# A change to a kernel

A Trainium2 kernel in raw Bass. Each change is traced through the code before it is run; then its result is given, and at the end why.

## The inputs

From the reference program:

~~~python
kernel_name = 'mk_gnn_preln_d4_gnn_r8_c3aec7'
~~~

The reference program's inputs, by name, type and shape:

~~~text
x: float32 [1250, 512]
src: int32 [20000]
dst: int32 [20000]
edge_type_2: int32 [20000]
node_vec1: float32 [1250, 1]
L0_gnn_f_w1: float32 [64, 16]
L0_gnn_f_b1: float32 [16]
L0_gnn_f_w2: float32 [16, 16]
L0_gnn_f_b2: float32 [16]
L0_gnn_s1_w: float32 [4, 16, 512]
L0_gnn_s1_b: float32 [4, 512]
L0_gnn_b1_w: float32 [4, 16, 512]
L0_gnn_b1_b: float32 [4, 512]
L0_gnn_wq: float32 [4, 512, 512]
L0_gnn_bq: float32 [4, 512]
L0_gnn_wk: float32 [4, 512, 512]
L0_gnn_bk: float32 [4, 512]
L0_gnn_wv: float32 [4, 512, 512]
L0_gnn_bv: float32 [4, 512]
L0_gnn_wo: float32 [4, 512, 512]
L0_gnn_bo: float32 [4, 512]
L0_gnn_s2_w: float32 [4, 16, 512]
L0_gnn_s2_b: float32 [4, 512]
L0_gnn_b2_w: float32 [4, 16, 512]
L0_gnn_b2_b: float32 [4, 512]
L0_gnn_m_w1: float32 [4, 512, 512]
L0_gnn_m_b1: float32 [4, 512]
L0_gnn_m_w2: float32 [4, 512, 512]
L0_gnn_m_b2: float32 [4, 512]
L1_gnn_wc: float32 [512, 512]
L1_gnn_wn: float32 [512, 512]
L1_gnn_bias: float32 [512]
L2_gnn_basis1: float32 [30, 512, 512]
L2_gnn_att1: float32 [2, 30]
L2_gnn_gate_w1: float32 [2, 512, 1]
L2_gnn_root1: float32 [512, 512]
L2_gnn_bias1: float32 [512]
L2_gnn_basis2: float32 [30, 512, 512]
L2_gnn_att2: float32 [2, 30]
L2_gnn_gate_w2: float32 [2, 512, 1]
L2_gnn_root2: float32 [512, 512]
L2_gnn_bias2: float32 [512]
L3_gnn_label: int32 [1]
L3_gnn_W1_l: float32 [512, 512]
L3_gnn_W1_r: float32 [512, 512]
L3_gnn_b1: float32 [512]
L3_gnn_W2_l: float32 [512, 512]
L3_gnn_W2_r: float32 [512, 512]
L3_gnn_b2: float32 [512]
~~~

## The kernel

This version passes the check below. Parts that the changes do not touch are left out, as marked.

~~~python
from contextlib import ExitStack
import numpy as np
import concourse.bass as bass
from concourse import mybir
F32, F32R, F16, BF16 = mybir.dt.float32, mybir.dt.float32r, mybir.dt.float16, mybir.dt.bfloat16
I32 = mybir.dt.int32
ALU, ACT, AX = mybir.AluOpType, mybir.ActivationFunctionType, mybir.AxisListType
N, D, E = 1250, 512, 20000
P = 125
T = N // P
KD = D // 128
HEADS, BLOCKS, BASES = 4, 4, 30
DH = D // HEADS
COND, FREQS = 16, 32
# ... lines 15 to 20 stand in the diff
QUARTER = 314
HALF = 2 * QUARTER
HALVES = (0, N - HALF)
COLS = ((0, 418), (418, 416), (834, 416))
WIDE = ((0, 512), (512, 512), (1024, 226))
EPS = 1e-5
BIG = 1.0e30
# ... lines 28 to 31 left out
        self.slot, self.full, self.reuse, self.emptied = slot, full, reuse, emptied
# ... lines 33 to 98 left out
        self.n, self.slot, self.kind, self.h, self.j, self.before = n, n % 2, kind, h, j, before
def plan_scores():
    out, last = [], [None, None]
    def add(kind, h, j):
        s = Score(len(out), kind, h, j, last[len(out) % 2])
        last[s.slot] = s
# ... lines 105 to 116 left out
def build(nc, a, out):
    stack = ExitStack()
    with stack:
        def sem(name):
            return stack.enter_context(nc.semaphore(name))
# ... lines 122 to 128 stand in the diff
        big = sb("big", [128, T * D], F32)
# ... lines 130 to 136 stand in the diff
        mv = sb("mv", [P, T, 2], F32)
        var = sb("var", [P, T], F32)
        rstd = sb("rstd", [P, T], F32)
        nmr = sb("nmr", [P, T], F32)
        mhalf = sb("mhalf", [P, T], F32)
# ... lines 142 to 147 stand in the diff
        def in_quarters(rows):
            return rows.rearrange("p (b n) -> p b n", n=QUARTER)
        def lin_ps(job, parts, n, c0=0):
            return ps[0:parts, 3072 + 512 * job.slot + c0:3072 + 512 * job.slot + c0 + n]
# ... lines 152 to 155 left out
        def scale_ps(t):
            return ps[0:P, (t % 2) * 1024:(t % 2) * 1024 + D]
        def turn_ps(t):
            return ps[:, (t % 2) * 1024 + 512:(t % 2) * 1024 + 1024].rearrange("p (k n) -> p k n", k=KD)
        lin_full = sem("lin_full")
# ... lines 161 to 167 stand in the diff
        slot_hot_ready = sem("slot_hot_ready")
        row_hot_ready = sem("row_hot_ready")
        edge_placed = sem("edge_placed")
        carry_ready = sem("carry_ready")
        onehot_ready = sem("onehot_ready")
# ... lines 173 to 185 stand in the diff
        silu_ready = sem("silu_ready")
        zexp_ready = sem("zexp_ready")
# ... lines 188 to 211 left out
        xbias_done = sem("xbias_done")
        out_done = sem("out_done")
# ... lines 214 to 220 stand in the diff
        fb1 = sk("fb1", [COND, 1], F32)
        fb2 = sk("fb2", [128, 1], F32)
        freq = sk("freq", [2 * FREQS, 1], F32)
        quarter = sk("quarter", [2 * FREQS, 1], F32)
# ... lines 225 to 229 left out
        zexp = hidT[0:COND, 1, :]
        silu = hidT[0:COND, 2, :]
# ... lines 232 to 246 stand in the diff
        etyp = sa("etyp", [P, EC], I32)
# ... lines 248 to 254 stand in the diff
        src1 = sa("src1", [P, EC], F32)
        dst1 = sa("dst1", [P, EC], F32)
        cnt = sa("cnt", [P, BUCKETS], F32)
# ... lines 258 to 262 left out
        base = sa("base", [P, BUCKETS], F32)
# ... lines 264 to 268 left out
        ic = sa("ic", [P, EC], I32)
        slot_row = sa("slot_row", [P, EC], F32)
        slot_col = sa("slot_col", [P, EC], F32)
        gi = sa("gi", [128, GROUPS + 1], F32)
# ... lines 273 to 281 stand in the diff
        sl = sb_in(att)
        qk_hi = sl("qk_hi", [128, 2, 2, N], F32R)
        qk_lo = sl("qk_lo", [128, 2, 2, N], F32R)
        prob = sl("prob", [P, 3, HALF], F32)
        pacc = sl("pacc", [P, N], F32)
        oT = sl("oT", [128, N], F32)
        xn = pacc[:, 0:2 * D].rearrange("p (s d) -> p s d", d=D)
# ... lines 289 to 302 stand in the diff
        so = sb_in(post)
        pieces = so("pieces", [P, 2, T, D], F32R)
        counts_r = so("counts_r", [P, 2, T, P], F32R)
        ct2 = so("ct2", [P, T, N], F16)
        agg = so("agg", [P, T, D], F32)
        ring = [so(f"basis{s}", [128, D], F32) for s in range(3)]
        py = so("py", [P, 2, D], F32)
        att_w = big[:, KD * N:KD * N + 4 * BASES].rearrange("p (a r b) -> p a r b", a=2, r=2)
# ... lines 311 to 314 left out
        post.close()
        mixed = [[big[:, r * KD * D:(r + 1) * KD * D].rearrange("p (k n) -> p k n", n=D) for r in range(2)],
                 [w[0], w[1]]]
        post_in = sem("post_in")
# ... lines 319 to 324 stand in the diff
        row_ready = sem("row_ready")
        first_piece = sem("first_piece")
# ... lines 327 to 338 left out
        def _(sp):
            for dst_, name in ((esrc, "src"), (edst, "dst"), (etyp, "edge_type_2")):
                sp.dma_start(dst_[:], a[name].rearrange("(p c) -> p c", c=EC)).then_inc(edges_in, 16)
            sp.dma_start(x[:], a["x"].rearrange("(t p) d -> p t d", p=P)).then_inc(pre_in, 16)
            for dst_, name in ((fw1, "L0_gnn_f_w1"), (fw2, "fw2_stack"), (fb1, "f_b1"), (fb2, "fb2_stack")):
# ... lines 344 to 360 stand in the diff
            sp.dma_start(stage, a["cw1"][0]).then_inc(stage_in, 16)
            with sp.Fori(0, BLOCKS) as i:
# ... lines 363 to 371 left out
                sp.wait_ge(lin_full, g["v"][-1].full)
                load(0, "wo", i)
                sp.wait_ge(lin_full, g["proj"][HEADS - 1][-1].full)
                load(1, "m_w1", i)
                load(2, "m_w2", i)
                sp.wait_ge(lin_full, g["out"][HEADS - 1][-1].full)
# ... lines 378 to 380 left out
                sp.wait_ge(lin_full, g["up"][-1].full)
                load(1, "wq", i + 1)
                sp.wait_ge(lin_full, g["down"][-1].full)
# ... lines 384 to 392 left out
            sp.dma_start(big[:, KD * N:KD * N + 4 * BASES], a["att"].partition_broadcast(128)).then_inc(att_in, 16)
# ... lines 394 to 404 left out
            sp.wait_ge(out_done, 16 * T)
        @block.gpsimd
# ... lines 407 to 414 stand in the diff
            nc.gpsimd.memset(tri[:], 1.0)
            nc.gpsimd.memset(ones_sq[:], 1.0)
            nc.gpsimd.memset(ident[:], 0.0)
            nc.gpsimd.memset(ident16[:], 0.0)
            nc.gpsimd.memset(mhalf[:], -0.5)
            nc.gpsimd.memset(ones_f[:], 1.0)
# ... lines 421 to 428 stand in the diff
            for half in range(2):
                rows = slice(half * FREQS, (half + 1) * FREQS)
                nc.gpsimd.drain()
                nc.gpsimd.iota(freq[rows, :], pattern=[[0, 1]], base=1, channel_multiplier=1,
                               allow_small_or_imprecise_dtypes=True)
                nc.gpsimd.memset(quarter[rows, :], 0.25 * half)
            nc.gpsimd.drain()
            nc.gpsimd.affine_select(out=tri[:], in_=tri[:], compare_op=ALU.is_gt, fill=0.0, base=0,
                                    pattern=[[1, P]], channel_multiplier=-1)
            nc.gpsimd.affine_select(out=ident[:], in_=ident[:], compare_op=ALU.not_equal, fill=1.0, base=0,
                                    pattern=[[-1, 128]], channel_multiplier=1)
# ... lines 440 to 458 stand in the diff
            def stack_matrices(ln, loads):
                pool.wait_ge(stage_in, loads)
                mine = cw[:, 2 * ln:2 * ln + 2, :]
                nc.gpsimd.tensor_tensor(mine, stage, zcol[:].unsqueeze(1).to_broadcast([128, 2, D]), ALU.add)
# ... lines 463 to 468 left out
            with pool.Fori(0, BLOCKS) as i:
                for half in range(2):
                    pool.wait_ge(var_ready, at(i, 2, 2 + half))
# ... lines 472 to 475 left out
                    pool.wait_ge(xn_ready, at(i, 2 * T, T * (half + 1)))
# ... lines 477 to 483 left out
                    for h in range(HEADS):
                        for j in range(2 * T):
                            n = h * 2 * T + j
                            c0 = HALF * (j // T)
                            nn = HALVES[j // T] + HALF - c0
# ... lines 489 to 492 left out
                            if j % T == 0:
                                nc.gpsimd.tensor_tensor(pacc[:, c0:c0 + nn], prob[:, n % 3, p0:p0 + nn],
                                                        zcol[0:P, :].to_broadcast([P, nn]), ALU.add).then_inc(psum_done, 1)
# ... lines 496 to 501 left out
            g = plan_post(walk)
# ... lines 503 to 509 stand in the diff
                nc.gpsimd.tensor_tensor(rstd[:], var[:], mhalf[:], ALU.pow).then_inc(rstd_ready, 1)
            def add_bias(rows, row, read):
                pool.wait_ge(row_ready, read)
                nc.gpsimd.tensor_tensor(x[:], x[:], rows[:, row:row + 1, :].to_broadcast([P, T, D]),
                                        ALU.add).then_inc(pbias_done, 1)
            def late_load(dst_, src_, job, signal):
                pool.wait_ge(lin_full, job.full)
                nc.gpsimd.dma_start(dst_, src_).then_inc(signal, 16)
            def matrix(name):
                return a[name].rearrange("(k p) n -> p k n", p=128)
            def count_rows(d):
# ... lines 521 to 532 stand in the diff
            pool.wait_ge(rows3_in, 32)
            add_bias(brow, 2, 4 * T)
            late_load(w[0][:], matrix("W2_r"), g["sage", 0][-1], pw_in)
        @block.vector
        def _(dve):
            V = nc.vector
            def statistics(count, summed=False):
# ... lines 540 to 549 left out
                V.scalar_tensor_tensor(out=nmr[:], in0=mv[:, :, 0], scalar=-1.0, in1=rstd[:],
                                       op0=ALU.mult, op1=ALU.mult).then_inc(norm_ready, 1)
# ... lines 552 to 558 stand in the diff
            V.drain()
            V.tensor_tensor(ge, key[:].unsqueeze(1).to_broadcast([P, BUCKETS + 1, EC]),
                            thr[:].unsqueeze(2).to_broadcast([P, BUCKETS + 1, EC]), ALU.is_ge)
# ... lines 562 to 573 left out
            dve.wait_ge(lin_full, jt.full)
            V.tensor_scalar(toti[:], lin_ps(jt, 128, BUCKETS), float(GROUP - 1), None,
                            ALU.add).then_inc(lin_empty[jt.slot], 1)
            V.tensor_copy(base[:], lin_ps(jb, P, BUCKETS)).then_inc(lin_empty[jb.slot], 1)
# ... lines 578 to 608 left out
            for c in range(EC):
# ... lines 610 to 613 left out
                V.tensor_scalar(slot_hot[:, c % 4, 1, :], col_iota[0:P, 0:SLOTS], slot_col[:, c:c + 1], dst1[:, c:c + 1],
                                ALU.is_equal, ALU.mult).then_inc(slot_hot_ready, 1)
            V.tensor_tensor(gcmp[:], egr[:].unsqueeze(1).to_broadcast([128, GROUPS + 1, BUCKETS]),
                            gi[:].unsqueeze(2).to_broadcast([128, GROUPS + 1, BUCKETS]), ALU.is_le)
# ... lines 618 to 629 stand in the diff
                dve.wait_ge(phase_ready, 16)
                V.tensor_scalar(turns, noise, freq[:], 1.0 / 16.0, ALU.mult, ALU.mult)
# ... lines 632 to 649 left out
            def cond_low(n):
                (c0, nn), job = COLS[n], cj[n]
                dve.wait_ge(cond_hi, n + 1)
                V.scalar_tensor_tensor(out=condS[64:128, c0:c0 + nn],
                                       in0=ps[64:128, 3072 + 512 * job.slot:3072 + 512 * job.slot + nn],
                                       scalar=fb2[64:128, :], in1=condS[64:128, c0:c0 + nn].bitcast(F32),
                                       op0=ALU.add, op1=ALU.subtract).then_inc(lin_empty[job.slot], 1)
            dve.wait_ge(edge_placed, EC)
# ... lines 658 to 689 stand in the diff
            V.tensor_copy(ident_r[:, 0:P], ident[0:P, 0:P])
# ... lines 691 to 693 left out
            with dve.Fori(0, BLOCKS) as i:
                walk.enter(i, LIN_PER_BLOCK)
                g = plan_block(walk)
                def scale_rows(ln):
                    for t in range(T):
# ... lines 699 to 703 left out
                        V.scalar_tensor_tensor(out=y[:, t % 2, :], in0=scale_ps(t), scalar=1.0, in1=xn[:, t % 2, :],
                                               op0=ALU.add, op1=ALU.mult).then_inc(scaled_ready, 1)
                statistics(at(i, 2, 2), True)
                scale_rows(0)
                def low_parts(h):
                    for n, job in enumerate(g["proj"][h]):
                        which, (c0, nn) = n // 3, COLS[n % 3]
                        dve.wait_ge(hi_ready, at(i, 6 * HEADS, 6 * h + n + 1))
                        V.scalar_tensor_tensor(out=qk_lo[:, h % 2, which, c0:c0 + nn], in0=lin_ps(job, 128, nn),
                                               scalar=bcol[:, which, h:h + 1],
                                               in1=qk_hi[:, h % 2, which, c0:c0 + nn].bitcast(F32),
                                               op0=ALU.add, op1=ALU.subtract).then_inc(lin_empty[job.slot], 1)
                def masked_max(h, j):
# ... lines 717 to 720 left out
                    V.tensor_tensor_reduce(out=score_ps(s.slot), in0=score_ps(s.slot), in1=in_quarters(mneg[:, t, c0:c0 + HALF]),
                                           scale=1.0, scalar=-BIG, op0=ALU.add, op1=ALU.max,
# ... lines 723 to 738 left out
                for h in range(HEADS):
                    for j in range(2 * T):
                        n = h * 2 * T + j
                        t, c0, nn = j % T, HALVES[j // T], HALF
# ... lines 743 to 778 left out
            def mix(n):
                for _ in range(2 * n):
# ... lines 781 to 784 left out
                    for r in range(2):
                        acc = mixed[layer][r][:, k, :]
                        scale = att_w[:, layer, r, b:b + 1]
# ... lines 788 to 868 left out
            for t in range(T):
                job = g["mean3", 0][t]
                dve.wait_ge(lin_full, job.full)
                V.scalar_tensor_tensor(out=agg[:, t, :], in0=lin_ps(job, P, D), scalar=per_node[:, t:t + 1],
                                       in1=brow[:, 0, :], op0=ALU.mult, op1=ALU.add).then_inc(lin_empty[job.slot], 1)
                V.drain()
                job = g["self3", 0][t]
                add_to(agg, t, job).then_inc(lin_empty[job.slot], 1)
# ... lines 877 to 887 left out
        def _(act):
            A = nc.scalar
# ... lines 890 to 892 left out
            cj = [walk.take() for _ in range(3)]
# ... lines 894 to 901 stand in the diff
                        A.activation(x[:, t, :], x[:, t, :], ACT.Relu, bias=nmr[:, t:t + 1], scale=rstd[:, t:t + 1]).then_inc(x0_ready, 1)
                    act.wait_ge(emb_ready, 1)
                    A.activation(emb, turns, ACT.Sin, scale=6.2831850)
                    A.drain().then_inc(emb_ready, 1)
                if g == PREP[1]:
                    for (c0, nn), job in zip(COLS, hj):
                        act.wait_ge(lin_full, job.full)
                        A.activation(z[:, c0:c0 + nn], lin_ps(job, COND, nn), ACT.Identity, bias=fb1[:]).then_inc(lin_empty[job.slot], 1)
                    A.drain()
                    A.activation(zexp, z, ACT.Exp, scale=-1.0).then_inc(zexp_ready, 1)
                if g in COND_AT:
                    (c0, nn), job = COLS[COND_AT.index(g)], cj[COND_AT.index(g)]
                    act.wait_ge(lin_full, job.full)
# ... lines 915 to 931 stand in the diff
                def norm(ln, count):
                    act.wait_ge(norm_ready, count)
                    for t in range(T + 1):
                        if t < T:
                            if t >= 2:
                                act.wait_ge(scaled_ready, at(i, 2 * T, ln * T + t - 1))
                            A.activation(xn[:, t % 2, :], x[:, t, :], ACT.Identity, bias=nmr[:, t:t + 1],
                                         scale=rstd[:, t:t + 1]).then_inc(xn_ready, 1)
                        if t:
                            act.wait_ge(turn_full, at(i, 2 * T, ln * T + t))
                            A.activation(yT[:, :, (t - 1) * P:t * P], turn_ps(t - 1)[:, :, 0:P], ACT.Copy).then_inc(turned_ready, 1)
                norm(0, at(i, 2, 2))
                act.wait_ge(blkc_in, at(i, 32, 32))
                def high_parts(h):
                    for n, job in enumerate(g["proj"][h]):
                        which, (c0, nn) = n // 3, COLS[n % 3]
                        act.wait_ge(lin_full, job.full)
                        A.activation(qk_hi[:, h % 2, which, c0:c0 + nn], lin_ps(job, 128, nn), ACT.Identity,
                                     bias=bcol[:, which, h:h + 1]).then_inc(hi_ready, 1)
                def max_row(h):
# ... lines 952 to 958 stand in the diff
                    act.wait_ge(pv_done, at(i, EXPS, h * 2 * T + (half + 1) * T))
                    if h == 0 and half == 0:
# ... lines 961 to 963 left out
                    A.activation(in_quarters(oT[:, HALVES[half]:HALVES[half] + HALF]), o_halves, ACT.Copy).then_inc(o_copied, 1)
# ... lines 965 to 967 left out
                for h in range(HEADS):
                    for j in range(2 * T):
# ... lines 970 to 974 left out
                        A.activation(in_quarters(prob[:, n % 3, :]), score_ps(s.slot), ACT.Exp, scale=DH ** -0.5).then_inc(exp_done, 1)
# ... lines 976 to 983 left out
                for n, job in enumerate(g["up"]):
                    k, (c0, nn) = n // 3, COLS[n % 3]
                    act.wait_ge(lin_full, job.full)
# ... lines 987 to 991 left out
            def turned(jobs, src_, func, to, ready=None, first=None, scaled=True):
                for t in range(T + 1):
                    if t < T:
# ... lines 995 to 998 left out
                        if scaled:
                            A.activation(py[:, t % 2, :], src_[:, t, :], func, bias=nmr[:, t:t + 1],
                                         scale=rstd[:, t:t + 1]).then_inc(row_ready, 1)
                        else:
                            A.activation(py[:, t % 2, :], src_[:, t, :], func).then_inc(row_ready, 1)
                    if t:
                        job = jobs[t - 1]
                        act.wait_ge(lin_full, job.full)
                        A.activation(to[:, :, (t - 1) * P:t * P],
                                     lin_ps(job, 128, KD * P).rearrange("p (k n) -> p k n", k=KD),
                                     ACT.Copy).then_inc(lin_empty[job.slot], 1)
            converted = []
            def convert_counts(counts, gathers, tiles):
                for t in tiles:
                    n = len(converted)
                    if n >= 2:
                        act.wait_ge(lin_full, converted[n - 2].full)
                    A.activation(counts_r[:, n % 2, :, :], counts[:, :, t * P:(t + 1) * P], ACT.Copy).then_inc(counts_ready, 1)
                    converted.append(gathers[t])
            def high_parts_and_counts(jobs, counts, gathers, scale=None):
                convert_counts(counts, gathers, range(2))
                for t, job in enumerate(jobs):
                    act.wait_ge(lin_full, job.full)
                    A.activation(pieces[:, 0, t, :], lin_ps(job, P, D), ACT.Copy,
                                 scale=1.0 if scale is None else scale(t)).then_inc(first_piece, 1)
                convert_counts(counts, gathers, range(2, T))
            def gate_logits(layer):
                job = g["gate", layer]
                act.wait_ge(lin_full, job.full)
                A.activation(gate[:].rearrange("p t r -> p (t r)"), lin_ps(job, P, 2 * T), ACT.Exp,
                             scale=-1.0).then_inc(lin_empty[job.slot], 1)
                A.drain().then_inc(gate_exp, 1)
                act.wait_ge(gate_ready, layer + 1)
            act.wait_ge(norm_ready, 10)
            turned(g["norm1"], x, ACT.Relu, yT)
            high_parts_and_counts(g["beta1"], ct, g["mean1"])
# ... lines 1035 to 1042 stand in the diff
            gate_logits(1)
            for r, counts in ((0, ct), (1, ct2)):
# ... lines 1045 to 1051 stand in the diff
        @block.tensor
        def _(pe):
            mm = nc.tensor.matmul
            walk = Walk()
            def reuse(job):
# ... lines 1057 to 1063 stand in the diff
            hj = [walk.take() for _ in range(3)]
            cj = [walk.take() for _ in range(3)]
            for c in range(EC):
                pe.wait_ge(row_hot_ready, c + 1)
                pe.wait_ge(slot_hot_ready, c + 1)
                mm(o_ps[:, 0:2 * SLOTS], row_hot[:, c % 4, :], slot_hot[:, c % 4, :, :].rearrange("p a s -> p (a s)"),
                   start=(c == 0), stop=(c == EC - 1)).then_inc(edge_placed, 1)
            for g in range(GROUPS):
                if g >= 2:
                    pe.wait_ge(run_ready, g - 1)
                for j in range(STEPS):
# ... lines 1075 to 1081 stand in the diff
                    pe.wait_ge(carry_ready, g)
                    pe.wait_ge(run_ready, g)
                    for c0, nn in WIDE:
                        last = mm(ps[0:P, (g % 2) * 1536 + c0:(g % 2) * 1536 + c0 + nn], carry[:, g % 2, :],
                                  run[:, (g - 1) % RUNS, c0:c0 + nn], start=False, stop=True)
                    last.then_inc(group_full, 1)
                if g == PREP[1]:
                    pe.wait_ge(pre_in, 80)
                    pe.wait_ge(emb_ready, 2)
                    for (c0, nn), job in zip(COLS, hj):
                        reuse(job)
                        mm(lin_ps(job, COND, nn), fw1[:], emb[:, c0:c0 + nn], start=True, stop=True).then_inc(lin_full, 1)
                if g in COND_AT:
# ... lines 1095 to 1097 left out
                    mm(lin_ps(job, 128, nn), fw2[:], silu[:, c0:c0 + nn], start=True, stop=True).then_inc(lin_full, 1)
            pe.wait_ge(run_ready, GROUPS)
            for s in range(T):
# ... lines 1101 to 1103 left out
                for t in range(T):
# ... lines 1105 to 1107 left out
                    last = nc.tensor.transpose(dst_ps[:, c0:c0 + P], ct[:, t, s * P:(s + 1) * P], ident16[:])
                last.then_inc(crow_ps_full, 1)
            pe.wait_ge(crow_copied, T)
            def row_product(job, lhs, t, weight):
                reuse(job)
                for k in range(KD):
                    last = mm(lin_ps(job, P, D), lhs[:, k, t * P:(t + 1) * P], weight[:, k, :],
                              start=(k == 0), stop=(k == KD - 1))
                last.then_inc(lin_full, 1)
            def col_product(job, lhs, chunk, weight, m):
                c0, nn = COLS[chunk]
                reuse(job)
                for k in range(KD):
                    last = mm(lin_ps(job, 128, nn), weight[:, k, m * 128:(m + 1) * 128], lhs[:, k, c0:c0 + nn],
                              start=(k == 0), stop=(k == KD - 1))
                last.then_inc(lin_full, 1)
            with pe.Fori(0, BLOCKS) as i:
# ... lines 1125 to 1127 left out
                def affine(ln):
                    for t in range(T + 1):
# ... lines 1130 to 1132 left out
                        if t:
# ... lines 1134 to 1137 left out
                            for k in range(KD):
# ... lines 1139 to 1141 left out
                                last = mm(o[:, 0:P], y[:, (t - 1) % 2, k * 128:(k + 1) * 128], ident[0:P, 0:P],
# ... lines 1143 to 1161 left out
                def max_scores(h, j):
# ... lines 1163 to 1165 left out
                    for b in range(2):
                        c0 = HALVES[j % 2] + b * QUARTER
                        last = mm(score_ps(s.slot)[:, b, :], qk_hi[:, h % 2, 0, t * P:(t + 1) * P],
# ... lines 1169 to 1185 left out
                def weighted_values(h, j):
# ... lines 1187 to 1190 left out
                    for b in range(2):
                        last = mm(o_halves[:, b, :], vrow[:, t, h * DH:(h + 1) * DH],
# ... lines 1193 to 1195 left out
                def max_row(h):
                    pe.wait_ge(neg_max_ready, at(i, HEADS, h + 1))
                    for n, job in enumerate(g["mrow"][h]):
                        reuse(job)
                        tiles = range(4 * n, min(4 * n + 4, T))
                        for t in tiles:
                            last = mm(lin_ps(job, 1, P + 1, (t - 4 * n) * (P + 1)), nmx[:, t:t + 1], ident_r[:],
# ... lines 1203 to 1219 left out
                for h in range(HEADS):
# ... lines 1221 to 1236 left out
                    for t in range(T):
                        last = mm(lin_ps(job, P, 1, t), pacc[:, t * P:(t + 1) * P], ones_f[0:P, 0:1], start=True, stop=True)
# ... lines 1239 to 1259 left out
            def turn(jobs):
                for t, job in enumerate(jobs):
# ... lines 1262 to 1264 left out
                    for k in range(KD):
                        last = nc.tensor.transpose(lin_ps(job, 128, P, k * P), py[:, t % 2, k * 128:(k + 1) * 128],
                                                   ident[0:P, 0:P])
                    last.then_inc(lin_full, 1)
# ... lines 1269 to 1271 left out
            def gather(job, t, first, self_=None):
# ... lines 1273 to 1280 left out
                for k in range(T):
                    if t == 0:
                        pe.wait_ge(pieces_ready, first + k + 1)
                    for piece in range(2):
                        last = mm(lin_ps(job, P, D), counts_r[:, slot, k, :], pieces[:, piece, k, :],
                                  start=(self_ is None and k == 0 and piece == 0), stop=(k == T - 1 and piece == 1))
                last.then_inc(lin_full, 1)
            def edge_counts(job, mats):
                reuse(job)
                for t in range(T):
# ... lines 1291 to 1297 stand in the diff
                row_product(job, yT, t, w[0])
            edge_counts(g["count"], ct)
            pe.wait_ge(w_in[1], 32 * BLOCKS + 16)
            for t in range(T):
                gather(g["mean1"][t], t, 0)
# ... lines 1303 to 1310 stand in the diff
                for t in range(T):
                    for k in range(KD):
                        last = mm(lin_ps(job, P, 2, 2 * t), lhs[:, k, t * P:(t + 1) * P], gate_w[:, layer, k, :],
                                  start=(k == 0), stop=(k == KD - 1))
                last.then_inc(lin_full, 1)
# ... lines 1316 to 1318 left out
                for r in range(2):
                    for t, job in enumerate(g["msg", layer, r]):
                        row_product(job, lhs, t, mixed[layer][r])
                    for t, job in enumerate(g["agg", layer, r]):
                        gather(job, t, T * (1 + 2 * layer + r), (lhs, w[2]) if r == 0 else None)
# ... lines 1324 to 1330 stand in the diff
                row_product(job, yT, t, w[0])
            for t in range(T):
# ... lines 1333 to 1387 left out
~~~

## The check

Each version is built for the chip and then run in the instruction-level simulator with its race detector on. The run must end, and the outputs must be finite and agree with the reference within bounds. A version can fail by a data race, a semaphore race, a deadlock, NaN or inf, wrong values, a read of memory that it has not written, or a refusal by the build. The simulator fills memory that was never written with NaN and refuses most reads of bytes that still belong to an earlier tile.

## Change 1, to the kernel above

~~~diff
--- before.py
+++ after.py
@@ -15,6 +15,7 @@
 EC = E // P
 BUCKETS = 2 * T
 RUNS = 4
+PLACE = T * N + 12
 GROUP, STEPS = 512, 4
 GROUPS = (E + BUCKETS * (GROUP - 1)) // GROUP
 SLOTS = GROUPS * STEPS
@@ -122,7 +123,7 @@
         def sb_in(ctx):
             return lambda name, shape, dt: ctx.enter_context(nc.sbuf_tensor(name, shape, dt))
         sb = sb_in(stack)
-        typed_t = nc.dram_tensor("typed_t", (2 * N, N), F16, kind="Internal").ap()
+        ct2_d = nc.dram_tensor("ct2_d", (N, N), F16, kind="Internal").ap()
         crow_d = nc.dram_tensor("crow_d", (N, N), F16, kind="Internal").ap()
         x = sb("x", [P, T, D], F32)
         yT = sb("yT", [128, KD, N], F32)
@@ -130,7 +131,6 @@
         vrow = big[0:P, :].rearrange("p (t d) -> p t d", d=D)
         hidT = big[:, 0:KD * N].rearrange("p (k n) -> p k n", n=N)
         w = [sb(f"w{s}", [128, KD, D], F32) for s in range(3)]
-        ct = sb("ct", [P, T, N], F16)
         ident = sb("ident", [128, 128], F32)
         brow = sb("brow", [P, 3, D], F32)
         stats = sb("stats", [P, T, 6], F32)
@@ -142,6 +142,10 @@
         ones_f = sb("ones_f", [128, 1], F32)
         zcol = sb("zcol", [128, 1], F32)
         tick = sb("tick", [1, MAXES], F32)
+        places = ExitStack()
+        typed = sb_in(places)("typed", [P, BUCKETS // T * PLACE // 2], I32)
+        places.close()
+        ct = sb("ct_place", [P, PLACE], F16)[:, 0:T * N].rearrange("p (t n) -> p t n", n=N)
         ps = stack.enter_context(nc.psum_tensor("ps", [128, 8 * 512], F32))
         def in_banks(p, c0):
             return ps[0:p, c0:c0 + 1024].rearrange("p (b n) -> p b n", n=512)[:, :, 0:QUARTER]
@@ -161,7 +165,6 @@
         lin_empty = [sem(f"lin_empty{s}") for s in range(2)]
         consts_set = sem("consts_set")
         edges_in = sem("edges_in")
-        rows_init = sem("rows_init")
         payload_ready = sem("payload_ready")
         ecount_ready = sem("ecount_ready")
         tri_done = sem("tri_done")
@@ -173,13 +176,13 @@
         onehot_used = sem("onehot_used")
         group_full = sem("group_full")
         run_ready = sem("run_ready")
-        rows_out = [sem(f"rows_out{s}") for s in range(RUNS)]
-        typed_in = [sem(f"typed_in{t}") for t in range(T // 2)]
+        bucket_placed = sem("bucket_placed")
+        ct2_out = [sem(f"ct2_out{t}") for t in range(T // 2)]
         ct_ready = sem("ct_ready")
         crow_ps_full = sem("crow_ps_full")
         crow_copied = sem("crow_copied")
         mneg_ready = sem("mneg_ready")
-        crow_out = [sem(f"crow_out{s}") for s in range(2)]
+        crow_out = [sem(f"crow_out{s}") for s in range(4)]
         pre_in = sem("pre_in")
         phase_ready = sem("phase_ready")
         emb_ready = sem("emb_ready")
@@ -214,7 +217,7 @@
         sums_read = sem("sums_read")
         keep = ExitStack()
         sk = sb_in(keep)
-        mneg = sk("mneg", [P, T, N], BF16)
+        mneg = sk("mneg", [P, PLACE], BF16)[:, 0:T * N].rearrange("p (t n) -> p t n", n=N)
         condS = sk("condS", [128, N + 2], F32R)
         fw1 = sk("fw1", [2 * FREQS, COND], F32)
         fw2 = sk("fw2", [COND, 128], F32)
@@ -232,15 +235,14 @@
         adj = ExitStack()
         sa = sb_in(adj)
         onehot_src = sa("onehot_src", [128, 4, N], F16)
-        onehot_dst = sa("onehot_dst", [128, 4, P], F16)
+        onehot_dst = sa("onehot_dst", [128, 2, STEPS, P], F16)
         col_iota = sa("col_iota", [128, N], F16)
         run = sa("run", [P, RUNS, N], F16)
         row_hot = sa("row_hot", [P, 4, 128], F16)
         slot_hot = sa("slot_hot", [P, 4, 2, SLOTS], F16)
         carry = sa("carry", [P, 2, P], F16)
-        typed1 = mneg[:].bitcast(F16)
-        crow = sa("crow", [P, 2, N], F16)
-        zero_row = sa("zero_row", [P, N], F16)
+        typed1 = mneg.bitcast(F16)
+        crow = sa("crow", [P, 4, N], F16)
         ident16 = sa("ident16", [P, P], F16)
         esrc = sa("esrc", [P, EC], I32)
         edst = sa("edst", [P, EC], I32)
@@ -248,7 +250,7 @@
         key = sa("key", [P, EC], F32)
         thr = sa("thr", [P, BUCKETS + 1], F32)
         ge = yT[0:P, :, :].rearrange("p k n -> p (k n)")[:, 0:(BUCKETS + 1) * EC].rearrange("p (b c) -> p b c", c=EC)
-        oh = mneg[:].rearrange("p t n -> p (t n)").bitcast(F32)[:, 0:BUCKETS * EC].rearrange("p (b c) -> p b c", c=EC)
+        oh = sa("oh", [P, BUCKETS, EC], F32)[:]
         incl = big[0:P, 0:BUCKETS * EC].rearrange("p (b c) -> p b c", c=EC)
         zero = sa("zero", [128, 1], F32)
         bsum = sa("bsum", [P, EC], F32)
@@ -273,9 +275,8 @@
         gcmp = sa("gcmp", [128, GROUPS + 1, BUCKETS], F32)
         bk = sa("bk", [128, GROUPS + 1], F32)
         same = sa("same", [128, GROUPS], F32)
-        rowf = sa("rowf", [128, GROUPS], F32)
-        rowi = sa("rowi", [128, GROUPS], I32)
-        part = sa("part", [128, 1], F32)
+        placef = sa("placef", [128, GROUPS], F32)
+        placei = sa("placei", [128, GROUPS], I32)
         es = sa("es", [128, 2, SLOTS], F32)
         adj.close()
         att = ExitStack()
@@ -289,14 +290,14 @@
         y = prob[:].rearrange("p s n -> p (s n)")[:, 0:2 * D].rearrange("p (s d) -> p s d", d=D)
         cw = sl("cw", [128, 4, D], F32R)
         stage = oT[:, 0:2 * D].rearrange("p (a d) -> p a d", d=D)
-        mrow = sl("mrow", [1, N], F32R)
+        mrow = sl("mrow", [128, N], F32R)
         bcol = sl("bcol", [128, 3, KD], F32)
         mxp = sl("mxp", [P, T, 2], F32)
         nmx = sl("nmx", [P, T], F32R)
         mx = sl("mx", [P, T], F32)
         ident_r = sl("ident_r", [P, P + 1], F32R)
         rden = sl("rden", [P, T], F32)
-        ones_r = sl("ones_r", [1, 128], F32R)
+        ones_r = sl("ones_r", [128, 128], F32R)
         att.close()
         keep.close()
         post = ExitStack()
@@ -319,6 +320,7 @@
         pw_in = sem("pw_in")
         ct2_in = sem("ct2_in")
         ctr_in = sem("ctr_in")
+        ct0_ready = sem("ct0_ready")
         basis_in = [sem(f"basis_in{s}") for s in range(3)]
         basis_used = sem("basis_used")
         xout_ready = sem("xout_ready")
@@ -344,17 +346,12 @@
                 sp.dma_start(dst_[:], a[name]).then_inc(pre_in, 16)
             for s, name in ((0, "wv"), (1, "wq"), (2, "wk")):
                 sp.dma_start(w[s][:], a[name][0].rearrange("(k p) n -> p k n", p=128)).then_inc(w_in[s], 16)
-            sp.wait_ge(consts_set, 1)
-            for b in range(BUCKETS):
-                sp.dma_start(typed_t[b * P:(b + 1) * P, :], zero_row[:]).then_inc(rows_init, 16)
             sp.wait_ge(payload_ready, 1)
             sp.dma_start(noise, a["node_vec1"].partition_broadcast(2 * FREQS)).then_inc(phase_ready, 16)
-            for s in range(RUNS):
-                sp.wait_ge(rows_out[s], 16 * ((GROUPS + RUNS - 1 - s) // RUNS))
+            sp.wait_ge(bucket_placed, GROUPS)
             for t in range(0, T, 2):
-                for r, to in ((0, ct), (1, typed1)):
-                    sp.dma_start(to[:, t:t + 2, :], typed_t[r * N + t * P:r * N + (t + 2) * P, :]
-                                 .rearrange("(t p) n -> p t n", p=P)).then_inc(typed_in[t // 2], 16)
+                sp.dma_start(ct2_d[t * P:(t + 2) * P, :].rearrange("(t p) n -> p t n", p=P),
+                             typed1[:, t:t + 2, :]).then_inc(ct2_out[t // 2], 16)
             walk = Walk()
             walk.n = 8
             sp.wait_ge(blk_done, 1)
@@ -407,8 +404,6 @@
         def _(pool):
             def drained_inc(s):
                 nc.gpsimd.drain().then_inc(s, 1)
-            nc.gpsimd.memset(zero_row[:], 0.0)
-            drained_inc(consts_set)
             nc.gpsimd.iota(thr[:], pattern=[[P, BUCKETS + 1]], base=0, channel_multiplier=0,
                            allow_small_or_imprecise_dtypes=True)
             nc.gpsimd.memset(zero[:], 0.0)
@@ -421,8 +416,6 @@
             nc.gpsimd.memset(zcol[:], 0.0)
             nc.gpsimd.memset(tick[:], 0.0)
             nc.gpsimd.iota(gi[:], pattern=[[1, GROUPS + 1]], base=0, channel_multiplier=0,
-                           allow_small_or_imprecise_dtypes=True)
-            nc.gpsimd.iota(part[:], pattern=[[0, 1]], base=0, channel_multiplier=1,
                            allow_small_or_imprecise_dtypes=True)
             nc.gpsimd.iota(col_iota[:], pattern=[[1, N]], base=1, channel_multiplier=0,
                            allow_small_or_imprecise_dtypes=True)
@@ -440,19 +433,19 @@
             nc.gpsimd.affine_select(out=ident16[:], in_=ident16[:], compare_op=ALU.not_equal, fill=1.0, base=0,
                                     pattern=[[-1, P]], channel_multiplier=1)
             drained_inc(consts_set)
+            nc.gpsimd.memset(typed[:], 0)
             pool.wait_ge(payload_ready, 1)
             for c in range(EC):
                 if c >= 4:
                     pool.wait_ge(edge_placed, c - 3)
                 nc.gpsimd.tensor_scalar(row_hot[:, c % 4, :], col_iota[0:P, 0:128], slot_row[:, c:c + 1], None,
                                         ALU.is_equal).then_inc(row_hot_ready, 1)
-            pool.wait_ge(rows_init, 16 * BUCKETS)
+            nc.gpsimd.drain()
             for g in range(GROUPS):
                 pool.wait_ge(run_ready, g + 1)
-                nc.gpsimd.indirect_dma_start(
-                    out=typed_t, out_offset=bass.IndirectOffsetOnAxis(ap=rowi[0:P, g:g + 1], axis=0),
-                    in_=run[:, g % RUNS, :], in_offset=None,
-                    bounds_check=2 * N - 1, oob_is_err=False).then_inc(rows_out[g % RUNS], 16)
+                place = pool.value_load(placei[0:1, g:g + 1], min_val=0, max_val=(PLACE + (T - 1) * N) // 2)
+                nc.gpsimd.tensor_copy(typed[:, bass.ds(place, N // 2)],
+                                      run[:, g % RUNS, :].bitcast(I32)).then_inc(bucket_placed, 1)
                 if g == PREP[0] - 2:
                     pool.wait_ge(var_ready, 1)
                     nc.gpsimd.tensor_tensor(rstd[:], var[:], mhalf[:], ALU.pow).then_inc(rstd_ready, 1)
@@ -503,7 +496,7 @@
             pool.wait_ge(blk_done, BLOCKS + 1)
             nc.gpsimd.memset(ones_h[:], 1.0)
             nc.gpsimd.drain().then_inc(consts_set, 1)
-            nc.gpsimd.dma_start(ct2[:], typed_t[N:2 * N, :].rearrange("(t p) n -> p t n", p=P)).then_inc(ct2_in, 16)
+            nc.gpsimd.dma_start(ct2[:], ct2_d.rearrange("(t p) n -> p t n", p=P)).then_inc(ct2_in, 16)
             pool.wait_ge(post_in, 48)
             def norm_power(count):
                 pool.wait_ge(var_ready, count)
@@ -521,12 +514,16 @@
                 return d.rearrange("(t p) n -> p t n", p=P)
             norm_power(10)
             add_bias(brow, 0, T)
-            late_load(ct[:], count_rows(typed_t[0:N, :]), g["mean1"][-1], ctr_in)
+            pool.wait_ge(lin_full, g["mean1"][-1].full)
+            pool.wait_ge(ct2_in, 16)
+            for t in range(T):
+                nc.gpsimd.tensor_tensor(ct[:, t, :], ct[:, t, :], ct2[:, t, :], ALU.subtract)
+            nc.gpsimd.drain().then_inc(ct0_ready, 1)
             norm_power(11)
             add_bias(brow, 2, 2 * T)
             late_load(w[2][:], matrix("root2"), g["agg", 0, 0][-1], pw_in)
             late_load(w[0][:], matrix("W1_l"), g["msg", 1, 0][-1], pw_in)
-            late_load(ct[:], count_rows(crow_d), g["agg", 1, 0][-1], ctr_in)
+            late_load(ct, count_rows(crow_d), g["agg", 1, 0][-1], ctr_in)
             late_load(w[2][:], matrix("W2_l"), g["agg", 1, 0][-1], pw_in)
             late_load(w[1][:], matrix("W1_r"), g["msg", 1, 1][-1], pw_in)
             norm_power(12)
@@ -552,7 +549,7 @@
             walk = Walk()
             jb, jt = walk.take(), walk.take()
             dve.wait_ge(edges_in, 48)
-            dve.wait_ge(consts_set, 2)
+            dve.wait_ge(consts_set, 1)
             V.tensor_scalar(key[:], etyp[:], 0.0, float(N), ALU.not_equal, ALU.mult)
             V.drain()
             V.tensor_tensor(key[:], key[:], edst[:], ALU.add)
@@ -618,12 +615,15 @@
             V.drain()
             V.tensor_reduce(bk[:], gcmp[:], AX.X, ALU.add)
             V.drain()
+            V.tensor_scalar(bk[:], bk[:], float(BUCKETS - 1), None, ALU.min)
+            V.drain()
             V.tensor_tensor(same[:], bk[:, 0:GROUPS], bk[:, 1:GROUPS + 1], ALU.is_equal)
-            V.tensor_scalar(rowf[:], bk[:, 0:GROUPS], float(P), part[:], ALU.mult, ALU.add)
-            V.drain()
-            V.scalar_tensor_tensor(out=rowf[:], in0=same[:], scalar=1.0e6, in1=rowf[:], op0=ALU.mult, op1=ALU.add)
-            V.drain()
-            V.tensor_copy(rowi[:], rowf[:])
+            V.tensor_scalar(placef[:], bk[:, 0:GROUPS], float(T), float((PLACE - T * N) // 2), ALU.is_ge, ALU.mult)
+            V.drain()
+            V.scalar_tensor_tensor(out=placef[:], in0=bk[:, 0:GROUPS], scalar=float(N // 2), in1=placef[:],
+                                   op0=ALU.mult, op1=ALU.add)
+            V.drain()
+            V.tensor_copy(placei[:], placef[:])
             def first_norm():
                 dve.wait_ge(pre_in, 80)
                 statistics(1)
@@ -658,32 +658,34 @@
             V.tensor_copy(es[:].rearrange("p a s -> p (a s)"), o_ps[:, 0:2 * SLOTS])
             V.drain()
             for g in range(GROUPS):
+                if g >= 2:
+                    dve.wait_ge(onehot_used, STEPS * (g - 1))
+                V.tensor_tensor(onehot_dst[:, g % 2, :, :], col_iota[:, 0:P].unsqueeze(1).to_broadcast([128, STEPS, P]),
+                                es[:, 1, g * STEPS:(g + 1) * STEPS].unsqueeze(2).to_broadcast([128, STEPS, P]), ALU.is_equal)
                 for j in range(STEPS):
                     n = g * STEPS + j
                     if n >= 4:
                         dve.wait_ge(onehot_used, n - 3)
-                    V.tensor_scalar(onehot_dst[:, n % 4, :], col_iota[:, 0:P], es[:, 1, n:n + 1], None, ALU.is_equal)
                     V.tensor_scalar(onehot_src[:, n % 4, :], col_iota[:], es[:, 0, n:n + 1], None, ALU.is_equal).then_inc(onehot_ready, 1)
-                if g:
-                    if g >= 3:
-                        dve.wait_ge(group_full, g - 1)
-                    V.tensor_scalar(carry[:, g % 2, :], ident16[:], same[0:P, g - 1:g], None, ALU.mult).then_inc(carry_ready, 1)
                 if g == PREP[0]:
                     first_norm()
                 if g == PREP[2]:
                     finish_silu()
                 if g - 2 in COND_AT:
                     cond_low(COND_AT.index(g - 2))
+            dve.wait_ge(bucket_placed, GROUPS)
             for t in range(T):
-                dve.wait_ge(typed_in[t // 2], 32)
                 V.tensor_tensor(ct[:, t, :], ct[:, t, :], typed1[:, t, :], ALU.add).then_inc(ct_ready, 1)
             for s in range(T):
                 dve.wait_ge(crow_copied, s + 1)
-                V.tensor_scalar(mneg[:, s, :], crow[:, s % 2, :], 0.0, -BIG, ALU.is_equal, ALU.mult).then_inc(mneg_ready, 1)
+                if s % 2 == 0:
+                    dve.wait_ge(ct2_out[s // 2], 16)
+                V.tensor_scalar(mneg[:, s, :], crow[:, s % 4, :], 0.0, -BIG, ALU.is_equal, ALU.mult).then_inc(mneg_ready, 1)
             dve.wait_ge(x0_ready, T)
-            for s in range(2):
-                dve.wait_ge(crow_out[s], 16 * (T // 2))
+            for s in range(4):
+                dve.wait_ge(crow_out[s], 16 * ((T + 3 - s) // 4))
             V.memset(ones_r[:].bitcast(F32), 1.0)
+            V.memset(mrow[:].bitcast(F32), 0.0)
             V.memset(condS[:, N:N + 2].bitcast(F32), 0.0)
             V.memset(ident_r[:].bitcast(F32), 0.0)
             V.drain()
@@ -894,8 +896,10 @@
             for g in range(GROUPS):
                 act.wait_ge(*((group_full, g) if g else (onehot_used, STEPS)))
                 if g >= RUNS:
-                    act.wait_ge(rows_out[g % RUNS], 16 * (g // RUNS))
+                    act.wait_ge(bucket_placed, g - RUNS + 1)
                 A.activation(run[:, g % RUNS, :], ps[0:P, (g % 2) * 1536:(g % 2) * 1536 + N], ACT.Copy).then_inc(run_ready, 1)
+                if g + 1 < GROUPS:
+                    A.activation(carry[:, (g + 1) % 2, :], ident16[:], ACT.Copy, scale=same[0:P, g:g + 1]).then_inc(carry_ready, 1)
                 if g == PREP[0]:
                     act.wait_ge(norm_ready, 1)
                     for t in range(T):
@@ -915,17 +919,17 @@
                     A.activation(condS[:, c0:c0 + nn], lin_ps(job, 128, nn), ACT.Identity, bias=fb2[:]).then_inc(cond_hi, 1)
             for s in range(T):
                 act.wait_ge(crow_ps_full, s + 1)
-                if s >= 2:
-                    act.wait_ge(crow_out[s % 2], 16 * (s // 2))
-                    act.wait_ge(mneg_ready, s - 1)
+                if s >= 4:
+                    act.wait_ge(crow_out[s % 4], 16 * (s // 4))
+                    act.wait_ge(mneg_ready, s - 3)
                 src_ps = ps[0:P, (s % 2) * 1024:(s % 2) * 1024 + 1024].bitcast(F16)
                 for t0, nt in ((0, 8), (8, T - 8)):
-                    A.activation(crow[:, s % 2, t0 * P:(t0 + nt) * P].rearrange("p (t n) -> p t n", n=P),
+                    A.activation(crow[:, s % 4, t0 * P:(t0 + nt) * P].rearrange("p (t n) -> p t n", n=P),
                                  src_ps[:, t0 * 128:t0 * 128 + nt * (P + 1)].rearrange("p (t n) -> p t n", n=P + 1)[:, :, 0:P],
                                  ACT.Copy)
                 A.drain().then_inc(crow_copied, 1)
                 act.wait_ge(crow_copied, s + 1)
-                act.dma_start(crow_d[s * P:(s + 1) * P, :], crow[:, s % 2, :]).then_inc(crow_out[s % 2], 16)
+                act.dma_start(crow_d[s * P:(s + 1) * P, :], crow[:, s % 4, :]).then_inc(crow_out[s % 4], 16)
             with act.Fori(0, BLOCKS) as i:
                 walk.enter(i, LIN_PER_BLOCK)
                 g = plan_block(walk)
@@ -952,7 +956,7 @@
                     for n, job in enumerate(g["mrow"][h]):
                         t0, t1 = 4 * n, min(4 * n + 4, T)
                         act.wait_ge(lin_full, job.full)
-                        A.activation(mrow[:, t0 * P:t1 * P].rearrange("o (t n) -> o t n", n=P),
+                        A.activation(mrow[0:1, t0 * P:t1 * P].rearrange("o (t n) -> o t n", n=P),
                                      lin_ps(job, 1, (t1 - t0) * (P + 1)).rearrange("o (t n) -> o t n", n=P + 1)[:, :, 0:P],
                                      ACT.Copy).then_inc(lin_empty[job.slot], 1)
                 def copy_o(h, half):
@@ -1035,8 +1039,7 @@
             act.wait_ge(norm_ready, 11)
             turned(g["norm2"], x, ACT.Relu, yT)
             gate_logits(0)
-            act.wait_ge(ctr_in, 16)
-            act.wait_ge(ct2_in, 16)
+            act.wait_ge(ct0_ready, 1)
             for r, counts in ((0, ct), (1, ct2)):
                 high_parts_and_counts(g["msg", 0, r], counts, g["agg", 0, r], lambda t: gate[:, t, r:r + 1])
             turned(g["turn2"], agg, ACT.Relu, hidT, ready=agg_ready, first=0, scaled=False)
@@ -1045,7 +1048,7 @@
                 high_parts_and_counts(g["msg", 1, r], counts, g["agg", 1, r], lambda t: gate[:, t, r:r + 1])
             act.wait_ge(norm_ready, 12)
             turned(g["norm3"], x, ACT.Relu, yT)
-            act.wait_ge(ctr_in, 32)
+            act.wait_ge(ctr_in, 16)
             high_parts_and_counts(g["sage", 0], ct, g["mean3", 0])
             turned(g["turn3"], agg, ACT.Tanh, hidT, ready=agg_ready, first=T, scaled=False)
             high_parts_and_counts(g["sage", 1], ct, g["mean3", 1])
@@ -1057,7 +1060,7 @@
                 if job.reuse is not None:
                     pe.wait_ge(lin_empty[job.slot], job.reuse)
             jb, jt = walk.take(), walk.take()
-            pe.wait_ge(consts_set, 2)
+            pe.wait_ge(consts_set, 1)
             pe.wait_ge(ecount_ready, 1)
             mm(lin_ps(jb, P, BUCKETS), tri[:], cnt[:], start=True, stop=True).then_inc(lin_full, 1)
             mm(lin_ps(jt, 128, BUCKETS), ones_sq[:], cnt[:], start=True, stop=True).then_inc(lin_full, 1)
@@ -1075,7 +1078,7 @@
                     n = g * STEPS + j
                     pe.wait_ge(onehot_ready, n + 1)
                     for c0, nn in WIDE:
-                        last = mm(ps[0:P, (g % 2) * 1536 + c0:(g % 2) * 1536 + c0 + nn], onehot_dst[:, n % 4, :],
+                        last = mm(ps[0:P, (g % 2) * 1536 + c0:(g % 2) * 1536 + c0 + nn], onehot_dst[:, g % 2, j, :],
                                   onehot_src[:, n % 4, c0:c0 + nn], start=(j == 0), stop=(g == 0 and j == STEPS - 1))
                     last.then_inc(onehot_used, 1)
                 if g:
@@ -1291,7 +1294,7 @@
                     for k in range(T):
                         last = mm(lin_ps(job, P, 1, t), mats[:, k, t * P:(t + 1) * P], ones_h[:], start=(k == 0), stop=(k == T - 1))
                 last.then_inc(lin_full, 1)
-            pe.wait_ge(consts_set, 3)
+            pe.wait_ge(consts_set, 2)
             turn(g["norm1"])
             pe.wait_ge(w_in[0], 32 * BLOCKS + 16)
             for t, job in enumerate(g["beta1"]):
@@ -1303,8 +1306,6 @@
                 row_product(g["self1"][t], yT, t, w[1])
             turn(g["norm2"])
             pe.wait_ge(w_in[2], 32 * BLOCKS + 16)
-            pe.wait_ge(ctr_in, 16)
-            pe.wait_ge(ct2_in, 16)
             for layer, lhs in ((0, yT), (1, hidT)):
                 job = g["gate", layer]
                 reuse(job)
@@ -1324,7 +1325,7 @@
                 if layer == 0:
                     turn(g["turn2"])
             turn(g["norm3"])
-            pe.wait_ge(ctr_in, 32)
+            pe.wait_ge(ctr_in, 16)
             edge_counts(g["degree"], ct)
             pe.wait_ge(pw_in, 64)
             for t, job in enumerate(g["sage", 0]):
~~~

### Trace

1. Hunks in order.
- `PLACE = T*N + 12` = 12512. `typed_t` becomes `ct2_d` (N, N).
- `ct` leaves its old place. `typed` is [125, 12512] I32, its stack is closed, and `ct_place` is opened at the same start.
- `rows_init`, `rows_out`, `typed_in` go; `bucket_placed` and five `ct2_out` come; `crow_out` becomes 4. `mneg` gets PLACE columns.
- `onehot_dst` is [128,2,4,P], `crow` has 4 slots, `zero_row` and `part` go, `oh` gets its own space, `placef`/`placei` replace `rowf`/`rowi`.
- `mrow` and `ones_r` go to 128 partitions. `ct0_ready` is new.
- SP: no zero rows; `typed1` is stored to `ct2_d`. Pool: `consts_set` rises once less early, `typed` is memset, and dynamic copies replace the indirect DMA; later `ct - ct2`.
- DVE: clip of `bk`, place arithmetic, batched `onehot_dst`, no `carry`, new waits, `mrow` memset. ACT: `carry`, crow ring of 4, `ct0_ready`. PE: changed indices and counts.

2. Does `typed` cover exactly `ct` and `mneg`? `typed` is 12512*4 = 50048 bytes. `ct_place` is 12512*2 = 25024 bytes, which is 782*32, so 32-byte padding adds nothing. `ps` is PSUM, and no SBUF tensor is printed between it and `mneg`, the first `sk` tensor. `mneg` therefore starts 25024 bytes into `typed`. Lines 152 to 155 and 188 to 211 are left out; they sit among views and semaphores.

3. Place values. Bucket 0 gives 0, bucket 9 gives 5625, bucket 10 gives 6250+6 = 6256 words = 25024 bytes, the start of `mneg`. Bucket 19 gives 11875+6 = 11881. `max_val` is (12512+11250)//2 = 11881. The end is 11881+625 = 12506, under 12512. In bounds.

4. Are intermediate groups harmful, now that nothing is skipped? GROUPS = 30220//512 = 59. Groups of one bucket copy running sums to one place in Pool order, the last one complete. Trailing groups had `bk` = 20, now clipped to 19. Then `same` is 1 after the last group of bucket 19, so their run is zero plus the carried sum, and the copy repeats the right answer. If bucket 19 is empty, `same` is 0 behind bucket 18 and zeros are written. An empty middle bucket keeps the memset zeros.

5. Does Pool order those overwrites? `tensor_copy(typed[:, bass.ds(place, N // 2)], ...)` for g and g+1 may hit the same bytes with no wait between. The Trainium skill (GPSIMD Engine Reference) says each core serves its own 16 partitions of every instruction and starts N+1 after finishing its share of N. Both copies write the same partitions, so each byte has one core as writer, in sequence. The stale case needs another core's partitions. The memset of `typed` is before `nc.gpsimd.drain()`. How the race detector treats same-engine overwrites is not settled here; some risk stays.

6. Is the copy legal and bit-true? `run[:, g % RUNS, :].bitcast(I32)` has 625 words, row pitch 2500 bytes, divisible by 4. Two fp16 values per word can exceed 2^24 as an integer. A copy with equal dtypes does no arithmetic; the Trainium skill (VectorE: DVE Perf Modes) names reinterpreting bf16 as INT32 for copies as "same bytes". That is about the Vector engine; for Pool int32 it is a small residual doubt.

7. `placei` before `value_load`? DVE writes it, drains later after the `es` copy, then raises `onehot_ready`; PE, ACT `run_ready` and Pool's `wait_ge(run_ready, g + 1)` follow. Ordered. There are 59 loads in an unrolled loop; how registers are handed out is builder behaviour.

8. Run ring. At g=4 ACT waits `bucket_placed` 1 (copy 0), at g=30 it waits 27 (copy 26, same slot 2), at g=58 it waits 55 (copy 54). Correct. Pool at g needs only `run_ready` g+1, so no cycle. At PREP[0]-2 Pool waits `var_ready`, raised by DVE at PREP[0]. DVE's onehots there need `onehot_used` 4*PREP[0], that is PE group PREP[0]-1, which needs runs through PREP[0]-3 only. No cycle.

9. Carry on ACT. Iteration 0 writes carry[1] with `same[0]`, as group 1 needs. Iteration g follows `group_full` g, so group g-1, last reader of slot (g+1)%2, is finished. The last write is at g=57 for group 58; PE waits `carry_ready` g. Activation with a per-partition scale is a supported operand. `same` and `ident16` reach ACT through DVE's and PE's signals.

10. `onehot_dst`. At g=2 the wait is `onehot_used` 4, at g=58 it is 228, each the end of group g-2. The broadcasts are both [128,4,125]. PE reads after `onehot_ready`, raised by the later in-order `onehot_src` instruction. `[:, g % 2, j, :]` picks the right step.

11. Reads of `typed`. DVE and SP both wait `bucket_placed` 59. Store t covers columns t and t+1 and signals `ct2_out[t//2]`. DVE waits it at even s before writing `mneg` s and s+1, which shares exactly those bytes. All five stores precede `blk_done`, hence Pool's `ct2` load.

12. Crow ring. s=4 waits `crow_out[0]` 16 and `mneg_ready` 1; s=9 waits `crow_out[1]` 32 and `mneg_ready` 6. Final counts (13-s)//4 are 3,3,2,2, matching ten stores.

13. `mrow` on 128 partitions. Rows 1 to 127 are memset to 0 and ACT writes only row 0, so a 128-deep product with ones equals the old one. The memset covers freed adj bytes, `same` and `placei` possibly among them; their ACT and Pool readers are behind `crow_copied` and `bucket_placed`. The matmul that reads `mrow` is left out.

14. Space. Adj grows by 12800+5000+1000-2500 = 16300 bytes. Adding the printed tensors: stack about 118150, keep about 30700 gives about 149000, adj about 72100 with guesses for lines left out, near 221100. Post is 118150 + 40960+10000+25000+20480+6144+4096 = 224830 and was accepted before. The limit is therefore above 224830, and adj appears to lie under it by about 3.7 KB. Lines 258 to 262 and 264 to 268 are left out, so this is likely, not exact.

15. Post phase. `ct` holds type 0 + type 1, so `ct - ct2` is type 0, exact in small fp16 counts. The subtraction waits `mean1` full, after PE's `edge_counts(g["count"], ct)` and ACT's conversions, and `ct2_in`. ACT then waits `ct0_ready`. PE gathers read `counts_r`, so its dropped waits fall away. `ctr_in` now has one load, matching both waits of 16. `consts_set` counts are 1 and 2 with matching increments.

16. No fault was found in the steps above. The riskiest access is the dynamic Pool copy into `typed` with repeated places; per-core in-order work and `wait_ge(bucket_placed, GROUPS)` close it. Remaining doubts are register supply for the 59 loads, the detector's view of same-engine overwrites, and the adj total. The forecast is a pass.

Verdict before the run: it passes the check (chance of passing: 77 in 100).

### Result

The version failed with a data race.

~~~text
RaceCondition: Single-core race (core 0)
WRITE(typed) without proper synchronization with prior op WRITE(typed) which is Pool instruction #186, but this WRITE is only synchronized with Pool instructions through #185.
Prior Instruction I-1004 :  PL TensorCopy out=[dt.int32@typed_set:R[Pool_tmp_1007][[12512, 125], [1, 625]]] in=[dt.int32@run_set:[[2500, 125], [1, 625]]]  update:S[bucket_placed]++1
Current Instruction I-1019 :  PL TensorCopy out=[dt.int32@typed_set:R[Pool_tmp_1022][[12512, 125], [1, 625]]] in=[dt.int32@run_set+625:[[2500, 125], [1, 625]]]  update:S[bucket_placed]++1
~~~

## Why change 1 failed

Another version passed the same check. Against the failing version:

~~~diff
--- before.py
+++ after.py
@@ -142,10 +142,6 @@
         ones_f = sb("ones_f", [128, 1], F32)
         zcol = sb("zcol", [128, 1], F32)
         tick = sb("tick", [1, MAXES], F32)
-        places = ExitStack()
-        typed = sb_in(places)("typed", [P, BUCKETS // T * PLACE // 2], I32)
-        places.close()
-        ct = sb("ct_place", [P, PLACE], F16)[:, 0:T * N].rearrange("p (t n) -> p t n", n=N)
         ps = stack.enter_context(nc.psum_tensor("ps", [128, 8 * 512], F32))
         def in_banks(p, c0):
             return ps[0:p, c0:c0 + 1024].rearrange("p (b n) -> p b n", n=512)[:, :, 0:QUARTER]
@@ -217,7 +213,10 @@
         sums_read = sem("sums_read")
         keep = ExitStack()
         sk = sb_in(keep)
-        mneg = sk("mneg", [P, PLACE], BF16)[:, 0:T * N].rearrange("p (t n) -> p t n", n=N)
+        typed = sk("typed", [P, PLACE], I32)
+        def per_node_rows(dt, half):
+            return typed[:, half * (PLACE // 2):(half + 1) * (PLACE // 2)].bitcast(dt)[:, 0:T * N].rearrange("p (t n) -> p t n", n=N)
+        ct, typed1, mneg = per_node_rows(F16, 0), per_node_rows(F16, 1), per_node_rows(BF16, 1)
         condS = sk("condS", [128, N + 2], F32R)
         fw1 = sk("fw1", [2 * FREQS, COND], F32)
         fw2 = sk("fw2", [COND, 128], F32)
@@ -241,7 +240,6 @@
         row_hot = sa("row_hot", [P, 4, 128], F16)
         slot_hot = sa("slot_hot", [P, 4, 2, SLOTS], F16)
         carry = sa("carry", [P, 2, P], F16)
-        typed1 = mneg.bitcast(F16)
         crow = sa("crow", [P, 4, N], F16)
         ident16 = sa("ident16", [P, P], F16)
         esrc = sa("esrc", [P, EC], I32)
@@ -302,6 +300,7 @@
         keep.close()
         post = ExitStack()
         so = sb_in(post)
+        so("ct_place", [P, PLACE], F16)
         pieces = so("pieces", [P, 2, T, D], F32R)
         counts_r = so("counts_r", [P, 2, T, P], F32R)
         ct2 = so("ct2", [P, T, N], F16)
@@ -444,6 +443,8 @@
             for g in range(GROUPS):
                 pool.wait_ge(run_ready, g + 1)
                 place = pool.value_load(placei[0:1, g:g + 1], min_val=0, max_val=(PLACE + (T - 1) * N) // 2)
+                if g:
+                    pool.wait_ge(bucket_placed, g)
                 nc.gpsimd.tensor_copy(typed[:, bass.ds(place, N // 2)],
                                       run[:, g % RUNS, :].bitcast(I32)).then_inc(bucket_placed, 1)
                 if g == PREP[0] - 2:
~~~

The message names two dynamic copies into `typed`: the prior one reads `run` at offset 0 (slot 0), the current one reads `run_set+625` (slot 1). These are likely g = 0 and g = 1. The current copy is ordered only through Pool instruction #185 and the prior copy is #186. Between them stand `pool.wait_ge(run_ready, g + 1)`, which ACT raises, and a `value_load`; neither waits for the prior copy to finish. With 20000 edges in 20 buckets and `GROUP` = 512, a bucket averages 1000 edges, so groups 0 and 1 likely share `place`.

The passing kernel wrote by indirect DMA and added `scalar=1.0e6` to the row of each unfinished group, so `bounds_check` dropped it and each bucket was written once.

The repair's `pool.wait_ge(bucket_placed, g)` makes copy g wait for g completions, including copy g-1. It gives real completion order, not just silence.

The rule comes from the message: Pool program order does not order two overlapping writes. On a chip, both copies start at partition 0 and cover the same 125 partitions, so each core rewrites only its own share. The Trainium skill (TensorE: Matmul & The Clock Gate) calls GPSIMD "per-Q7 strict FIFO", and its GPSIMD page warns only of a different core. So only the checker objects; no chip run shows it.

The trace in hindsight. Step 5 reached the exact pair and noted "with no wait between", then argued from the chip's cores and left the race detector "not settled here". Step 16 claimed `wait_ge(bucket_placed, GROUPS)` closes it. That wait sits on DVE and SP; it orders their reads after all copies and orders no copy against another.

The check runs a race detector, so order had to be shown by a drain or a semaphore. The printed Pool code uses `nc.gpsimd.drain()` between the memsets and `affine_select`, and the change adds one between `memset(typed[:], 0)` and the loop. Inside the loop there is none, and `bucket_placed` is never awaited by Pool. Step 4 had already found that groups of one bucket write one place repeatedly, which the old 1.0e6 offset prevented.

Step 14's 224830 bytes rest on an estimated stack.

To carry over. When skipped or unique writes become repeated Pool writes to the same bytes, look for a Pool wait or drain between consecutive writes. A final wait on the reader's engine does not order the writers, even where same-core order would protect the chip.
